# Rework of the hidden-layer squared-ReLU evacuation in the up projection: engine split, bank-release semaphores, scaling, and placement of the down-weight splits

A Trainium2 kernel in raw Bass, reviewed for correctness before it was run.

## The reference

~~~python
import numpy as np
import jax
import jax.numpy as jnp
def _softmax(x, axis=-1):
    return jax.nn.softmax(x, axis=axis)
def _gelu(x):
    return jax.nn.gelu(x, approximate=True)
def _silu(x):
    return jax.nn.silu(x)
def _sigmoid(x):
    return jax.nn.sigmoid(x)
def _layernorm(x, axis=-1, eps=1e-05):
    m = jnp.mean(x, axis=axis, keepdims=True)
    v = jnp.var(x, axis=axis, keepdims=True)
    return (x - m) / jnp.sqrt(v + eps)
def _scatter_add(tgt, idx, src, axis=0):
    return tgt.at[idx].add(src)
def _segment_sum(src, seg, n):
    return jax.ops.segment_sum(src, seg, n)
kernel_name = 'mk_flamingo_gated_d1_seqx_r4_b8ffee'
def setup_inputs(seed: int=0):
    np.random.seed(seed)
    _w = jnp.asarray
    def _rec_inputs():
        import jax
        import jax.numpy as jnp
        _rk = jax.random.key(seed)
        x = -0.0003929 + 0.9999 * jax.random.normal(jax.random.fold_in(_rk, 1), (16, 128, 1024), jnp.float32)
        _lenS = 128 - jax.random.randint(jax.random.fold_in(_rk, 7), (16,), 0, max(1, 128 // 4) + 1, jnp.int32)
        _lenS2 = 128 - jax.random.randint(jax.random.fold_in(_rk, 8), (16,), 0, max(1, 128 // 4) + 1, jnp.int32)
        _ctx_4096P = jax.random.normal(jax.random.fold_in(_rk, 11), (16, 16, 1024), jnp.float32)
        _ctx_4096c = jax.random.dirichlet(jax.random.fold_in(_rk, 511), 0.3 * jnp.ones((16,), jnp.float32), (16, 128))
        _ctx_4096t = jnp.einsum('bsk,bkd->bsd', _ctx_4096c, _ctx_4096P)
        _ctx_4096t = _ctx_4096t * jax.lax.rsqrt(jnp.mean(jnp.square(_ctx_4096t)) + 1e-12) * 0.953939
        ctx_4096 = 2.81802e-05 + 1.00001 * (_ctx_4096t + 0.3 * jax.random.normal(jax.random.fold_in(_rk, 611), (16, 128, 1024), jnp.float32))
        _g = jax.random.normal(jax.random.fold_in(_rk, 9001), (2, 1), jnp.float32)
        _g = jnp.sign(_g) * jnp.maximum(jnp.abs(_g), 1.0) + (_g == 0) * 1.0
        g_xattn = _g[0]
        g_ffn = _g[1]
        return (x, ctx_4096, g_xattn, g_ffn)
    x, ctx_4096, g_xattn, g_ffn = _rec_inputs()
    def _L0_xattn_setup():
        import jax, jax.numpy as jnp
        import numpy as np
        EPS = 1e-08
        def _cosine_sim(a, b):
            na = jnp.maximum(jnp.sqrt(jnp.sum(a * a, axis=1)), EPS)
            nb = jnp.maximum(jnp.sqrt(jnp.sum(b * b, axis=1)), EPS)
            return jnp.sum(a * b, axis=1) / (na * nb)
        key = jax.random.key(seed)
        k1, k2, k3 = jax.random.split(key, 3)
        B, C, T, O, K = (8, 128, 1024, 128, 3)
        feature = jax.random.normal(k1, (B, C, T), dtype=jnp.float32)
        embedding = jax.random.normal(k2, (B, C, T), dtype=jnp.float32)
        weight = jax.random.normal(k3, (O, C, K), dtype=jnp.float32) * 0.05
        return {'feature': feature, 'embedding': embedding, 'weight': weight}
    _L0_xattn_all = _L0_xattn_setup()
    _L0_xattn_in = {k: v for k, v in _L0_xattn_all.items() if k in ('weight',)}
    del _L0_xattn_all
    def _L0_ffn_setup():
        import jax, jax.numpy as jnp
        import numpy as np
        HID, INT, LAT, NE, K = (1024, 2048, 512, 8, 2)
        LN_EPS = 1e-05
        def _layernorm(x, gamma, beta):
            mu = jnp.mean(x, axis=-1, keepdims=True)
            var = jnp.var(x, axis=-1, keepdims=True)
            return (x - mu) * jax.lax.rsqrt(var + LN_EPS) * gamma + beta
        key = jax.random.key(seed)
        ks = jax.random.split(key, 8)
        s = lambda d: 1.0 / np.sqrt(d)
        return {'hidden_states': jax.random.normal(ks[0], (4, 512, HID), jnp.float32), 'gate_w': jax.random.normal(ks[1], (HID, NE), jnp.float32) * s(HID), 'up_w': jax.random.normal(ks[2], (HID, INT), jnp.float32) * s(HID), 'down_w': jax.random.normal(ks[3], (INT, HID), jnp.float32) * s(INT), 'fc1_w': jax.random.normal(ks[4], (HID, LAT), jnp.float32) * s(HID), 'fc2_w': jax.random.normal(ks[5], (LAT, HID), jnp.float32) * s(LAT), 'expert_w': jax.random.normal(ks[6], (LAT, LAT), jnp.float32), 'ln_gamma': jnp.ones((HID,), jnp.float32), 'ln_beta': jnp.zeros((HID,), jnp.float32)}
    _L0_ffn_all = _L0_ffn_setup()
    _L0_ffn_in = {k: v for k, v in _L0_ffn_all.items() if k in ('gate_w', 'up_w', 'down_w', 'fc1_w', 'fc2_w', 'expert_w', 'ln_gamma', 'ln_beta')}
    del _L0_ffn_all
    return {'x': x, 'ctx_4096': ctx_4096, 'g_xattn': g_xattn, 'g_ffn': g_ffn, 'L0_xattn_weight': _L0_xattn_in['weight'], 'L0_ffn_gate_w': _L0_ffn_in['gate_w'], 'L0_ffn_up_w': _L0_ffn_in['up_w'], 'L0_ffn_down_w': _L0_ffn_in['down_w'], 'L0_ffn_fc1_w': _L0_ffn_in['fc1_w'], 'L0_ffn_fc2_w': _L0_ffn_in['fc2_w'], 'L0_ffn_expert_w': _L0_ffn_in['expert_w'], 'L0_ffn_ln_gamma': _L0_ffn_in['ln_gamma'], 'L0_ffn_ln_beta': _L0_ffn_in['ln_beta']}
def reference(x, ctx_4096, g_xattn, g_ffn, L0_xattn_weight, L0_ffn_gate_w, L0_ffn_up_w, L0_ffn_down_w, L0_ffn_fc1_w, L0_ffn_fc2_w, L0_ffn_expert_w, L0_ffn_ln_gamma, L0_ffn_ln_beta):
    import jax
    import jax.numpy as jnp
    def _L0_xattn_ref(feature, embedding, weight):
        import jax, jax.numpy as jnp
        import numpy as np
        EPS = 1e-08
        def _cosine_sim(a, b):
            na = jnp.maximum(jnp.sqrt(jnp.sum(a * a, axis=1)), EPS)
            nb = jnp.maximum(jnp.sqrt(jnp.sum(b * b, axis=1)), EPS)
            return jnp.sum(a * b, axis=1) / (na * nb)
        B, C, T = feature.shape
        O = weight.shape[0]
        K = 3
        emb_l = jnp.pad(embedding[:, :, :-1], ((0, 0), (0, 0), (1, 0)))
        emb_r = jnp.pad(embedding[:, :, 1:], ((0, 0), (0, 0), (0, 1)))
        sim = jnp.stack([_cosine_sim(embedding, emb_l), _cosine_sim(embedding, embedding), _cosine_sim(embedding, emb_r)], axis=1)
        att = jnp.repeat(sim, C, axis=1)
        f_pad = jnp.pad(feature, ((0, 0), (0, 0), (1, 1)))
        inp_unf = jnp.stack([f_pad[:, :, k:k + T] for k in range(K)], axis=2)
        inp_unf = inp_unf.reshape(B, C * K, T)
        w_flat = weight.reshape(O, C * K)
        out = jnp.einsum('bit,oi->bot', inp_unf * att, w_flat)
        return out
    def _L0_ffn_ref(hidden_states, gate_w, up_w, down_w, fc1_w, fc2_w, expert_w, ln_gamma, ln_beta):
        import jax, jax.numpy as jnp
        import numpy as np
        HID, INT, LAT, NE, K = (1024, 2048, 512, 8, 2)
        LN_EPS = 1e-05
        def _layernorm(x, gamma, beta):
            mu = jnp.mean(x, axis=-1, keepdims=True)
            var = jnp.var(x, axis=-1, keepdims=True)
            return (x - mu) * jax.lax.rsqrt(var + LN_EPS) * gamma + beta
        logits = jnp.einsum('bsh,he->bse', hidden_states, gate_w)
        routing_weights, selected_experts = jax.lax.top_k(logits, K)
        h = jax.nn.relu(jnp.einsum('bsh,hi->bsi', hidden_states, up_w)) ** 2
        shared_out = jnp.einsum('bsi,ih->bsh', h, down_w)
        x_latent = jnp.einsum('bsh,hl->bsl', hidden_states, fc1_w)
        expert_out = jnp.einsum('bsl,lm->bsm', x_latent, expert_w)
        moe_out = expert_out * jnp.sum(routing_weights, axis=-1, keepdims=True)
        routed_out = jnp.einsum('bsl,lh->bsh', moe_out, fc2_w)
        return _layernorm(shared_out + routed_out, ln_gamma, ln_beta)
    x = x + jnp.tanh(g_xattn[0]) * _L0_xattn_ref(_layernorm(x, axis=-1), ctx_4096, L0_xattn_weight)
    x = x + jnp.tanh(g_ffn[0]) * _L0_ffn_ref(_layernorm(x, axis=-1), L0_ffn_gate_w, L0_ffn_up_w, L0_ffn_down_w, L0_ffn_fc1_w, L0_ffn_fc2_w, L0_ffn_expert_w, L0_ffn_ln_gamma, L0_ffn_ln_beta)
    return x
_drawn_inputs = setup_inputs
def setup_inputs(seed=0):
    import zlib
    import numpy as np
    out = dict(_drawn_inputs(seed))
    spreads = {'L0_ffn_ln_gamma': (1.0, 0.2), 'L0_ffn_ln_beta': (0.0, 0.1)}
    factors = {}
    for name, (base, spread) in spreads.items():
        noise = np.random.default_rng([zlib.crc32(name.encode()), seed]).standard_normal(out[name].shape)
        drawn = base * np.exp(spread * noise) if base else spread * noise
        out[name] = jnp.asarray(drawn.astype(out[name].dtype))
    for name, factor in factors.items():
        out[name] = (out[name] * factor).astype(out[name].dtype)
    return out
~~~

## The kernel before

This version passed the check below.

Parts that the change does not touch are left out, as marked.

~~~python
from contextlib import ExitStack
import concourse.bass as bass
from concourse import mybir
ALU = mybir.AluOpType
ACT = mybir.ActivationFunctionType
AX = mybir.AxisListType
F32 = mybir.dt.float32
F16 = mybir.dt.float16
BF16 = mybir.dt.bfloat16
I32 = mybir.dt.int32
P = 128
LN_EPS = 1e-5
COS_EPS = 1e-8
LOG_ACT = 10
LOG_W = 14
LAT_SHIFT = -15
HID_SHIFT = -45
WX, WG, WF1, WUP, W2E, WDN = range(6)
LO, HI = 0, 1
GROUP = 42
ORDER = [*(c for i in range(42) for c in (i, 43 + i, 86 + i)), 42, 85]
def flamingo_block(nc, x, ctx, g_xattn, g_ffn, w_xattn, w_gate, w_up, w_down, w_fc1, w_fc2,
                   w_expert, ln_gamma, ln_beta, out):
    B, C, T = x.shape
    IT = w_up.shape[1]
    LT = w_fc1.shape[1]
    NE = w_gate.shape[2]
    KB = T // P
    LAT = LT * P
    BB = 4
    NB = B // BB
    TOK = BB * C
    UT = LT + IT
    HALF = T // 2
    PAIR = TOK // 2
    G = 3
    NR = 4
    NSLOT = NR + G
    NT = T // P
    CTX = (NT + 1) * P
    D = B * T + 16
    S_IN = 16 * 2 * G
    T_ORDER = (2, 0, 1)
    with ExitStack() as es:
        def sb(name, shape, dt):
            return es.enter_context(nc.sbuf_tensor(name, shape, dt))
        def ps(name, shape):
            return es.enter_context(nc.psum_tensor(name, shape, F32))
        def sem(name):
            return es.enter_context(nc.semaphore(name))
        pair_dram = nc.dram_tensor("pair_scratch", (UT, P, 2 * KB * P), F16, kind="Internal").ap()
        sim_dram = nc.dram_tensor("sim_scratch", (G, D), F32, kind="Internal").ap()
# ... lines 53 to 67 left out
        hid = sb("hid", [P, IT * TOK], F32)
        hT = hid[:, :].bitcast(F16).rearrange("p (i s t) -> p i s t", i=IT, s=2)
        fc1_junk = hid[:, 0:2 * T].bitcast(BF16)
        squares = hid[:, 0:HALF].bitcast(BF16).rearrange("p (k i) -> p k i", k=KB)
# ... lines 72 to 78 left out
        bet = lgb[:, LT * TOK + T:]
        ring_f = sb("ring", [P, NR, T], F32)
        ring = ring_f[:, :, :].bitcast(F16).rearrange("p r (s k i) -> p r s k i", s=2, k=KB)
        home = sb("home", [P, BB, T], F32)
        work = sb("work", [P, 2, T], F32)
        ET = work[:, :, :].rearrange("p a (b l) -> p (a b) l", b=2)
# ... lines 85 to 90 left out
        f_buf = sb("f_buf", [P, T + 2], F32)
        hbuf = side_a[:, :].rearrange("p (b t) -> p b t", b=2)
        x_pair = sides_a[:, :].bitcast(F16).rearrange("p (k s i) -> p k s i", k=KB, s=2)
        ctx_first = [xT_f[:, CTX * j:CTX * j + CTX] for j in range(3)]\
# ... lines 95 to 97 left out
        U = [u_buf[:, :, :].bitcast(F16).rearrange("p g (s t) -> p g s t", s=2),
# ... lines 99 to 121 left out
        wp = sb("wp", [P, 8], F32)
        coef = sb("coef", [P, 8], F32)
        c_x, c_s, c_r, c_first = (coef[:, k:k + 1] for k in range(4))
        st = sb("st", [P, 3, 2, 6], F32)
        mv = sb("mv", [P, 3, 2], F32)
# ... lines 127 to 145 left out
        def slot(t):
            s = t % NSLOT
            return ring[:, s] if s < NR else slot_u[:, s - NR]
        const_rdy = sem("const_rdy")
        small_in, g_in, gb_in = sem("small_in"), sem("g_in"), sem("gb_in")
# ... lines 151 to 160 left out
        simrow_out, edge_out = sem("simrow_out"), sem("edge_out")
        ring_in = [sem(f"ring_in{k}") for k in range(NR)]
        slot_out = [sem(f"slot_out{k}") for k in range(NSLOT)]
        out_done = sem("out_done")
        tanh_rdy = sem("tanh_rdy")
        amax_rdy, amax_all, scale_rdy = sem("amax_rdy"), sem("amax_all"), sem("scale_rdy")
        wx_hi, wx_rdy, gate_hi, gate_w_rdy = sem("wx_hi"), sem("wx_rdy"), sem("gate_hi"), sem("gate_w_rdy")
        w2_done, w2_out, w2_rdy, w2_sq = sem("w2_done"), sem("w2_out"), sem("w2_rdy"), sem("w2_sq")
        w2_hi, w2_lo = sem("w2_hi"), sem("w2_lo")
        fc1_hi, fc1_rdy = sem("fc1_hi"), sem("fc1_rdy")
        stg_hi, stg_rdy = sem("stg_hi"), sem("stg_rdy")
        dn_sq, dn_hi = sem("dn_sq"), sem("dn_hi")
        dn_rdy = sem("dn_rdy")
        prod1, prod0, prod_used = sem("prod1"), sem("prod0"), sem("prod_used")
        s0_rdy, nrm_rdy, simo_rdy = sem("s0_rdy"), sem("nrm_rdy"), sem("simo_rdy")
        var_rdy = [sem(f"var_rdy{k}") for k in range(3)]
        std_rdy = [sem(f"std_rdy{k}") for k in range(3)]
        rs_rdy = [sem(f"rs_rdy{k}") for k in range(3)]
        f_rdy, t_rdy, f_hi, f_lo_v, f_lo_p = sem("f_rdy"), sem("t_rdy"), sem("f_hi"), sem("f_lo_v"), sem("f_lo_p")
        t_first = sem("t_first")
        p_done, comb = sem("p_done"), sem("comb")
        xn_rdy, tr_done, xt_hi, xt_rdy = sem("xn_rdy"), sem("tr_done"), sem("xt_hi"), sem("xt_rdy")
        xp_hi, xp_rdy, turn_begun, turned = sem("xp_hi"), sem("xp_rdy"), sem("turn_begun"), sem("turned")
        home_rdy = sem("home_rdy")
        up_done, up_evac = sem("up_done"), sem("up_evac")
        relu_rdy, sq_hid, h_hi, h_rdy = sem("relu_rdy"), sem("sq_hid"), sem("h_hi"), sem("h_rdy")
        l_hi = sem("l_hi")
        gate_done, rw_rdy = sem("gate_done"), sem("rw_rdy")
        s_done, r_done, s_evac, r_evac = sem("s_done"), sem("r_done"), sem("s_evac"), sem("r_evac")
        y_nrm, y_fin = sem("y_nrm"), sem("y_fin")
        r_half, nrm_half, fin_half = sem("r_half"), sem("nrm_half"), sem("fin_half")
        EARLY = NSLOT - NR
        W2_SPLIT = {8: (0, 1), 9: (1, 2), 12: (2, 3), 13: (3, 4)}
        DN_SQUARE = {1: (0,), 2: (1,), 3: (2,), 4: (3, 14), 5: (4, 15), 6: (5, 6), 7: (7, 8), 8: (9,), 9: (10,),
                     10: (11,), 11: (12, 13)}
        SQUARED = [c for t in sorted(DN_SQUARE) for c in DN_SQUARE[t]]
        DN_ROW = [2, 3, 4, 5, 6, 7, 2, 3, 4, 5, 6, 7, 4, 5]
        SUM_T, SCALE_T = 11, 13
        DN_SPLIT = {13: (0, 2), 14: (2, 4), 15: (4, 6), 16: (6, 8), 17: (8, 10), 18: (10, 12), 19: (12, 13)}
        DN_LATE = range(13, IT)
        SIM_T = (3, 6, 9, 12)
        SIM_FIRST = (4, 7, 9, 12)
        CTX_FIRST = {4: 1, 7: 2, 9: 3}
        COS_T = 13
        X_T = 8
        XATTN_AT, XATTN_FIRST = (5, 0, 0, 0), (12, 12, 10, 6)
        def out_of(t):
            return slot_out[t % NSLOT], 16 * (t // NSLOT + 1)
        def sims_loads(m, j):
            if isinstance(m, int) and m == 0:
                return S_IN
            return S_IN * m if j == 0 else S_IN * (G * m - G + j)
        def x_loads(m, j):
            return 16 * (2 * m - 1 + j // (BB - 1)) if j % (BB - 1) == 0 else 16 * m
        def s_of(m, j):
            return S_first[j % 3] if isinstance(m, int) and m == 0 else S_block[min(j, 1)]
        def s_sem(m, j):
            return sim_first[j] if isinstance(m, int) and m == 0 else sim_in[min(j, 1)]
        def b_of(m, j):
            return j % 2 if isinstance(m, int) and m == 0 else 0
        def dn_first(c):
            return hid[:, DN_ROW[c] * T:(DN_ROW[c] + 1) * T] if c < IT - 2 else dn_raw(c)
        def dn_raw(c):
            if c < IT - 2:
                return big[:, (c + 2) * T:(c + 3) * T]
            return lgb[:, LT * TOK + (c - IT + 2) * T:LT * TOK + (c - IT + 3) * T]
        block = es.enter_context(nc.Block())
        @block.sync
        def _(sp):
# ... lines 230 to 267 left out
            def load_tile(t):
                sp.dma_start(ring_f[:, t % NR, :].bitcast(F16), pair_dram[t]).then_inc(ring_in[t % NR], 16)
            def store_tile(t):
                sp.dma_start(pair_dram[t], slot(t).rearrange("p s k i -> p (s k i)"))\
# ... lines 272 to 310 left out
            def up_half(n, phase_a):
                m = n + 1
                for t in range(NR, UT):
                    sp.wait_ge(up_done, ahead(UT * n + t - NR + 1))
                    load_tile(t)
                    if t == NR:
                        store_out(n - 1, BB - 1)
                        if phase_a:
# ... lines 319 to 330 left out
            def down_half(n, phase_a, first=False):
                m = n + 1
                for j in range(BB):
# ... lines 334 to 338 left out
                    if j == 0:
                        tiles, rows = ahead(UT * m), ahead(IT * m)
                        sp.wait_ge(up_done, tiles)
                        sp.wait_ge(h_rdy, rows)
                        if first:
                            for s in range(NR):
                                sp.wait_ge(slot_out[s], 16 * ((UT - 1 - s) // NSLOT + 1))
                        load_x(m, 2)
                        load_sims(m, 1)
# ... lines 348 to 361 left out
                    if j == BB - 1:
                        load_tile(1)
                        sims_used(m, j)
                        for t in range(2, NR):
                            load_tile(t)
                        sp.wait_ge(home_rdy, ahead(q - BB))
# ... lines 368 to 518 left out
        def _(act):
# ... lines 520 to 525 left out
            def f_rows(m, j):
# ... lines 527 to 529 left out
                if first:
# ... lines 531 to 534 left out
                    act.activation(f, home[:, j, :], ACT.Identity, bias=rs_x[:, 1, j:j + 1],
                                   scale=rs_x[:, 0, j:j + 1]).then_inc(f_rdy, 1)
                else:
                    act.wait_ge(t_rdy, G * q)
                    act.activation(f, x_buf[j], ACT.Identity, bias=rs[:, LX, 1:2],
                                   scale=rs[:, LX, 0:1]).then_inc(f_rdy, 1)
            def f_his(m, j):
                q, b = BB * m + j, b_of(m, j)
                act.wait_ge(p_done, 2 * q)
                for n, k in enumerate(T_ORDER):
                    act.wait_ge(t_rdy, G * q + n + 1)
                    act.activation(U[b][:, k, 0, :], s_of(m, j)[k], ACT.Copy).then_inc(f_hi, 1)
            def x1_normal(m, j):
                first = isinstance(m, int) and m == 0
                act.wait_ge(rs_rdy[L1], BB * m + j + 1)
                act.activation(scr[j % 2 if first else 0], home[:, j, :] if first else x_buf[j],
                               ACT.Identity, bias=rs[:, L1, 1:2], scale=rs[:, L1, 0:1]).then_inc(xn_rdy, 1)
            def x_hi(m, j):
                act.drain()
                if not (isinstance(m, int) and BB * m + j == BB):
                    act.wait_ge(turned, 16 * (BB * (m - 1) + j))
                act.activation(x_pair[:, :, 0, :], scr[0].rearrange("p (k i) -> p k i", k=KB), ACT.Copy)\
                    .then_inc(xp_hi, 1)
            def first_xt_hi(j, h):
                act.wait_ge(tr_done, 2 * j + h + 1)
                act.activation(xT[:, 4 * h:4 * h + 4, 0, P * j:P * j + P],
                               turn_bank[h].rearrange("p (k t) -> p k t", k=4), ACT.Copy).then_inc(xt_hi, 1)
            def finish(n, j):
                q = BB * n + j
                std(LY, q)
                act.wait_ge(rs_rdy[LY], q + 1)
                act.activation(y[:, :], y[:, :], ACT.Identity, bias=rs[:, LY, 1:2],
                               scale=rs[:, LY, 0:1]).then_inc(y_nrm, 1)
            def take_s(n, j, phase_a):
                act.wait_ge(s_done, BB * n + j + 1)
                if not (isinstance(n, int) and BB * n + j == 0):
                    act.wait_ge(out_done, 16 * (BB * n + j))
                act.activation(y[:, :], psS[:, :], ACT.Copy, scale=c_s).then_inc(s_evac, 1)
            def up_half(n, phase_a, first=False):
                m = n + 1
                for t in range(UT):
                    act.wait_ge(up_done, UT * n + t + 1)
                    bank = up_bank[t % NR]
                    if t < LT:
                        act.activation(lat[:, t, 0, :], bank, ACT.Copy, scale=2.0 ** LAT_SHIFT)\
                            .then_inc(l_hi, 1)
                    else:
                        i = IT * n + t - LT
                        buf = hbuf[:, t % 2, :]
                        if t >= LT + 2:
                            act.wait_ge(h_rdy, i - 1)
                        act.activation(buf, bank, ACT.Relu, scale=2.0 ** HID_SHIFT).then_inc(relu_rdy, 1)
                    if first and EARLY + t < IT:
                        act.wait_ge(*out_of(t))
                        tile_hi(EARLY + t)
                    if first:
                        for c in range(*DN_SPLIT.get(t, (0, 0))):
                            dn_split_hi(c)
                    if t >= LT:
                        act.wait_ge(sq_hid, i + 1)
                        act.activation(hT[:, t - LT, 0, :], hbuf[:, t % 2, :], ACT.Copy).then_inc(h_hi, 1)
                    if phase_a and t == X_T:
                        std(LX, BB * m)
                        f_rows(m, 0)
                    if phase_a and t == COS_T:
                        norms(m)
                    if first:
                        for l in range(*W2_SPLIT.get(t, (0, 0))):
                            w2_split_hi(l)
                        for c in DN_SQUARE.get(t, ()):
                            act.wait_ge(dnsq_in[c] if c < IT - 2 else dnraw_in[c], 16)
                            act.activation(psP[:, 0:2, :], dn_first(c).rearrange("p (h t) -> p h t", h=2),
                                           ACT.Square, accum_out=fro[:, LT + c:LT + c + 1])
                            act.drain().then_inc(dn_sq, 1)
                    if first and t in CTX_FIRST:
                        act.wait_ge(prod_used, 2 * (BB + CTX_FIRST[t]))
                        act.dma_start(scr_a[:, :], ctx[BB + CTX_FIRST[t]]).then_inc(ctx_in, 16)
                if first:
                    for s in range(NR, NSLOT):
                        act.wait_ge(slot_out[s], 16 * ((UT - 1 - s) // NSLOT + 1))
                if phase_a:
                    f_his(m, 0)
            def w2_split_hi(l):
                act.wait_ge(scale_rdy, 4)
                if l >= 2:
                    act.wait_ge(w2_rdy, l - 1)
                act.activation(hi_tmp[:, l % 2, :], w2_raw[:, l, :], ACT.Copy, scale=wsc[:, W2E:W2E + 1])\
                    .then_inc(w2_hi, 1)
            def dn_split_hi(c):
                act.wait_ge(scale_rdy, 5)
                act.wait_ge(dnraw_in[c], 16)
                if c >= 2:
                    act.wait_ge(dn_rdy, c - 1)
                act.activation(dn[:, c, HI, :], dn_raw(c), ACT.Copy, scale=wsc[:, WDN:WDN + 1])\
                    .then_inc(dn_hi, 1)
            def tile_hi(it):
                act.activation(slot(LT + it)[:, 0], up_raw(it), ACT.Copy, scale=wsc[:, WUP:WUP + 1])\
                    .then_inc(stg_hi, 1)
            def down_half(n, phase_a, first=False):
                m = n + 1
                for j in range(BB):
                    if first and j == 0:
                        for c in DN_LATE:
                            dn_split_hi(c)
                    if phase_a:
                        if j < BB - 1:
# ... lines 641 to 653 left out
                if not phase_a:
                    std(LY, B - 1)
                    act.wait_ge(rs_rdy[LY], B)
                    for h in range(2):
                        yh = y[:, HALF * h:HALF * h + HALF]
                        act.activation(yh, yh, ACT.Identity, bias=rs[:, LY, 1:2], scale=rs[:, LY, 0:1])\
                            .then_inc(nrm_half, 1)
                    for h in range(2):
# ... lines 662 to 664 left out
            def up_square(it):
                act.wait_ge(upraw_in[it // 2], 16)
                act.drain()
                act.activation(squares, up_raw(it), ACT.Square, accum_out=nmx[:, it:it + 1])
            def w2_evac(l):
                act.wait_ge(w2_done, l + 1)
                if l == 2:
                    act.wait_ge(prod_used, 2 * BB)
                act.activation(w2_raw[:, l, :], (psS if l % 2 == 0 else psR)[:, :], ACT.Copy)\
                    .then_inc(w2_out, 1)
            def w2_squares(l):
                act.drain()
                act.activation(squares.rearrange("p k i -> p (k i)"), w2_raw[:, l, :], ACT.Square,
                               accum_out=fro[:, l:l + 1])
                act.drain().then_inc(w2_sq, 1)
            def ctx_squares(j):
                act.wait_ge(prod1, j + 1)
                act.activation(ctx_first[j], ctx_first[j], ACT.Square).then_inc(prod0, 1)
            act.dma_start(g_col[:, 0:1], g_xattn.rearrange("(a b) -> a b", a=1).broadcast_to([P, 1]))\
                .then_inc(g_in, 16)
# ... lines 685 to 698 left out
            act.wait_ge(scale_rdy, 1)
            act.activation(wx[:, :, 0, :], wx_raw.rearrange("p (g o) -> p g o", g=G), ACT.Copy,
                           scale=wsc[:, WX:WX + 1]).then_inc(wx_hi, 1)
            act.activation(gate[:, :, 0:NE], gate_raw, ACT.Copy, scale=wsc[:, WG:WG + 1]).then_inc(gate_hi, 1)
            act.wait_ge(f1_in, 16)
            act.activation(fc1_junk, fc1_flat, ACT.Square, accum_out=amx[:, WF1:WF1 + 1])
            act.drain().then_inc(amax_rdy, 1)
            w2_evac(2)
# ... lines 707 to 714 left out
            for t in range(LT):
                act.activation(slot(t)[:, 0], fc1_raw[:, t], ACT.Copy, scale=wsc[:, WF1:WF1 + 1])\
                    .then_inc(fc1_hi, 1)
            first_xt_hi(0, 0)
# ... lines 719 to 753 left out
        def _(dve):
            def half_stats(k, src, h):
                dve.bn_stats(st[:, k, h, :], src[:, HALF * h:HALF * h + HALF])
            def stats(k, src, mvk, sdk, halves=(0, 1)):
# ... lines 758 to 761 left out
                dve.drain()
                dve.tensor_scalar(sdk[:, 0:1], mvk[:, 1:2], LN_EPS, None, ALU.add).then_inc(var_rdy[k], 1)
            def scale_bias(k, q, scale, mvk, sdk, rsk):
                dve.wait_ge(std_rdy[k], q + 1)
                dve.reciprocal(sdk[:, 2:3], sdk[:, 1:2])
# ... lines 767 to 770 left out
                dve.drain()
                dve.tensor_scalar(rsk[:, 0:1], sdk[:, 2:3], sdk[:, 3:4], scale, ALU.mult, ALU.mult)
                dve.drain()
                dve.tensor_scalar(rsk[:, 1:2], mvk[:, 0:1], rsk[:, 0:1], -1.0, ALU.mult, ALU.mult)
                dve.drain().then_inc(rs_rdy[k], 1)
            def normalise(k, q, src, scale, halves=(0, 1)):
                stats(k, src, mv[:, k, :], sd[:, k, :], halves)
                scale_bias(k, q, scale, mv[:, k, :], sd[:, k, :], rs[:, k, :])
            def sums(m, j):
                first = isinstance(m, int) and m == 0
# ... lines 781 to 789 left out
            def cosines(m):
                dve.drain().then_inc(s0_rdy, 1)
                dve.wait_ge(nrm_rdy, m + 1)
                a, b, c = nrm[:, :, :], nt[:, 0], nt[:, 1]
                dve.tensor_scalar(a, a, COS_EPS, None, ALU.max)
                dve.drain()
                dve.reciprocal(b, a)
# ... lines 797 to 800 left out
                dve.drain()
                dve.tensor_scalar(a, a, 0.5, COS_EPS, ALU.mult, ALU.max)
                dve.drain()
                dve.tensor_tensor(nt[:, 0, :, 0:NT], nrm[:, :, 0:NT], nrm[:, :, 1:NT + 1], ALU.mult)
# ... lines 805 to 848 left out
            def x_stats_first():
# ... lines 850 to 857 left out
                v, s, r, c = (sd_x[:, k, :] for k in range(4))
                dve.tensor_scalar(v, mv_x[:, :, 1], LN_EPS, None, ALU.add)
                dve.drain().then_inc(var_rdy[LX], BB)
                dve.wait_ge(std_rdy[LX], BB)
# ... lines 862 to 884 left out
            def pow2(lo, hi, src, mult, add):
                dve.tensor_scalar(src, src, 2.0 ** -80, None, ALU.max)
                dve.drain()
                dve.tensor_scalar(wexp[:, lo:hi], src.bitcast(I32), mult, add, ALU.mult, ALU.add)
                dve.drain()
                dve.tensor_scalar(wsc[:, lo:hi].bitcast(I32), wexp[:, lo:hi], -2.0 ** 23,
                                  (254 + LOG_W) * 2.0 ** 23, ALU.mult, ALU.add)
                dve.tensor_scalar(wp[:, lo:hi].bitcast(I32), wexp[:, lo:hi], 2.0 ** 23, None, ALU.mult)
                dve.drain()
            def take_r(n, j):
# ... lines 895 to 902 left out
            def routing(n):
# ... lines 904 to 909 left out
                for j in range(BB):
                    dve.max(top[:, j, :], lg[:, j, :])
                dve.drain()
                dve.tensor_tensor(rw[:, :], top[:, :, 0], top[:, :, 1], ALU.add)
                dve.drain()
                dve.tensor_scalar(rw[:, :], rw[:, :], c_r, None, ALU.mult)
                dve.drain()
            def w2_split_lo(l):
                dve.wait_ge(w2_hi, l + 1)
                dve.scalar_tensor_tensor(out=w2[:, l, LO, :], in0=w2_raw[:, l, :], scalar=wsc[:, W2E:W2E + 1],
                                         in1=hi_tmp[:, l % 2, :], op0=ALU.mult, op1=ALU.subtract)\
                    .then_inc(w2_lo, 1)
            def dn_lo(c):
                dve.wait_ge(dn_hi, c + 1)
                dve.scalar_tensor_tensor(out=dn[:, c, LO, :], in0=dn_raw(c), scalar=wsc[:, WDN:WDN + 1],
                                         in1=dn[:, c, HI, :], op0=ALU.mult, op1=ALU.subtract)\
                    .then_inc(dn_rdy, 1)
            def tile_lo(it):
                dve.wait_ge(stg_hi, it + 1)
                dve.scalar_tensor_tensor(out=slot(LT + it)[:, 1], in0=up_raw(it), scalar=wsc[:, WUP:WUP + 1],
                                         in1=slot(LT + it)[:, 0], op0=ALU.mult, op1=ALU.subtract)\
                    .then_inc(stg_rdy, 1)
            def norm_sum(k, c0, c1):
                dve.tensor_reduce(amx[:, k:k + 1], fro[:, c0:c1], AX.X, ALU.add)
                dve.drain().then_inc(amax_rdy, 1)
            def norm_scale(k, turn):
                dve.wait_ge(amax_all, turn)
                dve.tensor_copy(amr[:, k:k + 1], norm_at[k])
                dve.drain()
                pow2(k, k + 1, amr[:, k:k + 1], 2.0 ** -24, 63.5)
            def down_scale():
                norm_scale(WDN, 5)
                dve.tensor_scalar(coef[:, 4:5], wp[:, WUP:WUP + 1], wp[:, WUP:WUP + 1],
                                  wp[:, WDN:WDN + 1], ALU.mult, ALU.mult)
                dve.drain()
                dve.tensor_scalar(c_s, coef[:, 4:5], 2.0 ** -17, None, ALU.mult)
                dve.drain().then_inc(scale_rdy, 1)
            def up_half(n, phase_a, first=False):
                m = n + 1
                for t in range(UT):
                    bank = up_bank[t % NR]
                    if t < LT:
                        dve.wait_ge(l_hi, LT * n + t + 1)
                        dve.scalar_tensor_tensor(out=lat[:, t, 1, :], in0=bank, scalar=2.0 ** LAT_SHIFT,
                                                 in1=lat[:, t, 0, :], op0=ALU.mult, op1=ALU.subtract)\
                            .then_inc(up_evac, 1)
                    else:
                        i = IT * n + t - LT
                        dve.wait_ge(relu_rdy, i + 1)
                        dve.scalar_tensor_tensor(out=hbuf[:, t % 2, :], in0=bank, scalar=0.0,
                                                 in1=hbuf[:, t % 2, :], op0=ALU.max, op1=ALU.mult)
                        dve.drain().then_inc(up_evac, 1)
                        dve.drain().then_inc(sq_hid, 1)
                    for j in range(BB if phase_a else 0):
                        if t == (SIM_FIRST if first else SIM_T)[j]:
                            sums(m, j)
                    if first and EARLY + t < IT:
                        tile_lo(EARLY + t)
                    if first and t == SCALE_T:
                        down_scale()
                    if first:
                        for c in range(*DN_SPLIT.get(t, (0, 0))):
                            dn_lo(c)
                    if t >= LT:
                        dve.wait_ge(h_hi, i + 1)
                        dve.tensor_tensor(hT[:, t - LT, 1, :], hbuf[:, t % 2, :], hT[:, t - LT, 0, :],
                                          ALU.subtract).then_inc(h_rdy, 1)
                    if phase_a and t == X_T:
                        x_stats(m, 0)
                    if phase_a and t == COS_T:
                        cosines(m)
                    if first and t == SUM_T:
                        dve.wait_ge(dn_sq, IT)
                        norm_sum(WDN, LT, LT + IT)
                    if first:
                        for l in range(*W2_SPLIT.get(t, (0, 0))):
                            w2_split_lo(l)
                routing(n)
                if phase_a:
                    f_los(m, 0)
            def down_half(n, phase_a, first=False):
                m = n + 1
                for j in range(BB):
                    if first and j == 0:
                        for c in DN_LATE:
                            dn_lo(c)
                    if phase_a:
                        if j < BB - 1:
                            x_stats(m, j + 1)
                        combine(m, j)
                        x_lo(m, j)
                        if j < BB - 1:
# ... lines 1002 to 1029 left out
            dve.wait_ge(small_in, 32)
            dve.tensor_reduce(amx[:, WX:WX + 1], wx_raw, AX.X, ALU.max, apply_absolute_value=True)
            dve.tensor_reduce(amx[:, WG:WG + 1], gate_raw, AX.XY, ALU.max, apply_absolute_value=True)
            dve.drain().then_inc(amax_rdy, 1)
            dve.wait_ge(amax_all, 1)
# ... lines 1035 to 1039 left out
            dve.tensor_scalar(c_x, wp[:, WX:WX + 1], th[:, 0:1], 2.0 ** -(LOG_ACT + LOG_W), ALU.mult, ALU.mult)
            dve.tensor_scalar(c_first, th[:, 0:1], 2.0 ** -LOG_ACT, None, ALU.mult)
            dve.drain()
            dve.wait_ge(wx_hi, 1)
# ... lines 1044 to 1069 left out
            dve.wait_ge(amax_all, 3)
            dve.tensor_reduce(amr[:, WUP:WUP + 1], norm_at[WUP], AX.X, ALU.max)
            dve.drain()
            pow2(WUP, WUP + 1, amr[:, WUP:WUP + 1], 2.0 ** -24, 63.5)
# ... lines 1074 to 1078 left out
            norm_scale(W2E, 4)
            dve.tensor_scalar(coef[:, 5:6], wp[:, WF1:WF1 + 1], wp[:, W2E:W2E + 1], wp[:, WG:WG + 1],
                              ALU.mult, ALU.mult)
            dve.drain()
            dve.tensor_scalar(c_r, coef[:, 5:6], 2.0 ** -(2 * LOG_ACT + 3 * LOG_W + LAT_SHIFT), None, ALU.mult)
            dve.drain().then_inc(scale_rdy, 1)
            up_half(0, True, first=True)
# ... lines 1086 to 1092 left out
        def _(pe):
# ... lines 1094 to 1119 left out
                                       U_first[j % 2][:, k, HALF * h:HALF * h + HALF], start=(n == 0), stop=(n == G - 1))
                    mm.then_inc(p_done, 1)
            def turn_first(j, h):
                if h == 0:
                    pe.wait_ge(xn_rdy, j + 1)
                if j > 0:
                    pe.wait_ge(xt_rdy, 2 * (j - 1) + h + 1)
                else:
                    pe.wait_ge(scale_rdy, h + 1)
                for k in range(4):
                    mm = pe.transpose(turn_bank[h][:, P * k:P * k + P],
                                      scr[j % 2][:, P * (4 * h + k):P * (4 * h + k) + P], ident[:, :])
                mm.then_inc(tr_done, 1)
            def tile(rows, t, cols):
                for k in range(KB):
                    for a, b in ((0, 0), (0, 1), (1, 0)):
                        mm = pe.matmul(up_bank[t % NR][:, cols], rows[:, a, k, :], xT[:, k, b, cols],
                                       start=(k == 0 and a == 0 and b == 0), stop=(k == KB - 1 and a == 1),
                                       skip_group_check=True)
                return mm
            def first_up_half():
                pe.wait_ge(xt_rdy, 2 * BB)
                for t in range(LT):
                    tile(slot(t), t, slice(PAIR, TOK)).then_inc(up_done, 1)
                    if t == 0:
                        norm_over_rows(WUP, IT, 3)
                norm_over_rows(W2E, 1, 4)
                for t in range(LT, UT):
                    pe.wait_ge(stg_rdy, t - LT + 1)
                    pe.wait_ge(up_evac, t - NR + 1)
                    tile(slot(t), t, slice(0, TOK)).then_inc(up_done, 1)
                    if t == SCALE_T + 1:
                        norm_over_rows(WDN, 1, 5)
                gates(0)
            def up_half(n):
                pe.wait_ge(turned, 16 * BB * n)
                for t in range(UT):
                    pe.wait_ge(ring_in[t % NR], 16 * ((n - 1) * (UT // NR) + t // NR + 1))
                    if t >= NR:
                        pe.wait_ge(up_evac, UT * n + t - NR + 1)
                    else:
                        pe.wait_ge(s_evac if t < 2 else r_evac, BB * n)
                    tile(ring[:, t % NR], t, slice(0, TOK)).then_inc(up_done, 1)
                gates(n)
            def gates(n):
                if not (isinstance(n, int) and n == 0):
                    pe.wait_ge(rw_rdy, n)
                for j in range(BB):
                    c0 = 128 + 2 * NE * j
                    for k in range(KB):
                        pe.matmul(psM[:, c0:c0 + 2 * NE], xT[:, k, 0, P * j:P * j + P], gate[:, k, :],
                                  start=(k == 0), stop=False, skip_group_check=True)
                        mm = pe.matmul(psM[:, c0:c0 + NE], xT[:, k, 1, P * j:P * j + P], gate[:, k, 0:NE],
                                       start=False, stop=(k == KB - 1), skip_group_check=True)
                mm.then_inc(gate_done, 1)
            def shared(j, i0, i1, first=False):
                mm = None
                for i in range(i0, i1):
                    if first:
                        pe.wait_ge(dn_rdy, i + 1)
                    for a, b in ((0, HI), (0, LO), (1, HI)):
                        for h in range(2):
                            mm = pe.matmul(psS[:, HALF * h:HALF * h + HALF], hT[:, i, a, P * j:P * j + P],
                                           dn[:, i, b, HALF * h:HALF * h + HALF],
                                           start=(i == 0 and a == 0 and b == HI),
                                           stop=(i == IT - 1 and a == 1))
                return mm
            def routed(j, l0, l1, halves=(0, 1)):
                for l in range(l0, l1):
                    for a, b in ((0, HI), (0, LO), (1, HI)):
                        for h in halves:
                            mm = pe.matmul(psR[:, HALF * h:HALF * h + HALF], lat[:, l, a, P * j:P * j + P],
                                           w2[:, l, b, HALF * h:HALF * h + HALF],
                                           start=(l == 0 and a == 0 and b == HI),
                                           stop=(l == LT - 1 and a == 1))
                return mm
            def down_half(n, phase_a, first=False):
                m = n + 1
                for j in range(BB):
                    q = BB * n + j
                    if j == 0:
                        pe.wait_ge(up_evac, UT * (n + 1) - 2)
                        pe.wait_ge(h_rdy, IT * (n + 1) - 2)
                        if first:
                            pe.wait_ge(w2_rdy, LT)
                    else:
                        pe.wait_ge(s_evac, q)
                    done = 0
                    if phase_a:
                        done = (XATTN_FIRST if first else XATTN_AT)[j]
                        shared(j, 0, done, first and j == 0)
                        xattn(m, j)
                    if j == 0:
                        shared(j, done, IT - 2, first)
                        done = IT - 2
                        pe.wait_ge(h_rdy, IT * (n + 1))
                    shared(j, done, IT, first and j == 0).then_inc(s_done, 1)
                    if j > 0:
                        pe.wait_ge(r_evac, q)
                    else:
                        pe.wait_ge(up_evac, UT * (n + 1))
                    if not phase_a and j == BB - 1:
                        for h in range(2):
                            routed(j, 0, LT, (h,)).then_inc(r_half, 1)
                        continue
                    routed(j, 0, LT).then_inc(r_done, 1)
            def expert_fc2(l):
                pe.wait_ge(e_in, 16)
                pe.wait_ge(f2_in, 16)
                if l >= 2:
                    pe.wait_ge(w2_out, l - 1)
                acc = psS if l % 2 == 0 else psR
                for k in range(LT):
                    for h in range(2):
                        mm = pe.matmul(acc[:, HALF * h:HALF * h + HALF], ET[:, k, P * l:P * l + P],
                                       fc2_raw[:, k, HALF * h:HALF * h + HALF],
                                       start=(k == 0), stop=(k == LT - 1))
                mm.then_inc(w2_done, 1)
            pe.wait_ge(const_rdy, 1)
            expert_fc2(0)
            expert_fc2(1)
# ... lines 1241 to 1276 left out
def kernel(**inputs):
# ... lines 1278 to 1282 left out
    B, C, T = x.shape
    spots = np.arange(P)[:, None] * (T // P) + np.arange(T // P + 1)
    ctx_rows = np.pad(ctx, ((0, 0), (0, 0), (0, 1))).transpose(0, 2, 1)[:, spots].reshape(B, P, -1)
    laid = {
# ... lines 1287 to 1302 left out
    for name in laid:
        a = np.ascontiguousarray(laid[name])
        arrays[f"in_{name}"] = a
        args.append(nc.dram_tensor(f"in_{name}", a.shape, mybir.dt.from_np(a.dtype), kind="ExternalInput").ap())
    out = nc.dram_tensor("out_rows", tuple(x.shape), F32, kind="ExternalOutput").ap()
# ... lines 1308 to 1311 left out
~~~

## The change

The hidden activation is now evacuated from PSUM by one ScalarE Relu, which frees the bank at once. ScalarE then squares the SBUF copy straight into the fp16 high half, and VectorE squares it in fp32 to form the low half. Bank release is split into `lat_evac` for the latent tiles and `up_evac` for the hidden tiles, which removes a ScalarE–VectorE round trip per tile. The power-of-two scales are adjusted to match. The down-weight splits move behind the hidden work, with more of them deferred to the first down half, where TensorE now waits for hidden rows one at a time.

~~~diff
--- before.py
+++ after.py
@@ -13,9 +13,9 @@
 COS_EPS = 1e-8
 LOG_ACT = 10
 LOG_W = 14
 LAT_SHIFT = -15
-HID_SHIFT = -45
+HID_SHIFT = -23
 WX, WG, WF1, WUP, W2E, WDN = range(6)
 LO, HI = 0, 1
 GROUP = 42
 ORDER = [*(c for i in range(42) for c in (i, 43 + i, 86 + i)), 42, 85]
@@ -181,10 +181,10 @@
         p_done, comb = sem("p_done"), sem("comb")
         xn_rdy, tr_done, xt_hi, xt_rdy = sem("xn_rdy"), sem("tr_done"), sem("xt_hi"), sem("xt_rdy")
         xp_hi, xp_rdy, turn_begun, turned = sem("xp_hi"), sem("xp_rdy"), sem("turn_begun"), sem("turned")
         home_rdy = sem("home_rdy")
-        up_done, up_evac = sem("up_done"), sem("up_evac")
-        relu_rdy, sq_hid, h_hi, h_rdy = sem("relu_rdy"), sem("sq_hid"), sem("h_hi"), sem("h_rdy")
+        up_done, lat_evac, up_evac = sem("up_done"), sem("lat_evac"), sem("up_evac")
+        h_hi, h_rdy = sem("h_hi"), sem("h_rdy")
         l_hi = sem("l_hi")
         gate_done, rw_rdy = sem("gate_done"), sem("rw_rdy")
         s_done, r_done, s_evac, r_evac = sem("s_done"), sem("r_done"), sem("s_evac"), sem("r_evac")
         y_nrm, y_fin = sem("y_nrm"), sem("y_fin")
@@ -195,16 +195,16 @@
                      10: (11,), 11: (12, 13)}
         SQUARED = [c for t in sorted(DN_SQUARE) for c in DN_SQUARE[t]]
         DN_ROW = [2, 3, 4, 5, 6, 7, 2, 3, 4, 5, 6, 7, 4, 5]
         SUM_T, SCALE_T = 11, 13
-        DN_SPLIT = {13: (0, 2), 14: (2, 4), 15: (4, 6), 16: (6, 8), 17: (8, 10), 18: (10, 12), 19: (12, 13)}
-        DN_LATE = range(13, IT)
+        DN_SPLIT = {13: (0, 2), 14: (2, 4), 15: (4, 6), 16: (6, 8), 17: (8, 10)}
+        DN_LATE = range(10, IT)
         SIM_T = (3, 6, 9, 12)
         SIM_FIRST = (4, 7, 9, 12)
         CTX_FIRST = {4: 1, 7: 2, 9: 3}
         COS_T = 13
         X_T = 8
-        XATTN_AT, XATTN_FIRST = (5, 0, 0, 0), (12, 12, 10, 6)
+        XATTN_AT, XATTN_FIRST = (5, 0, 0, 0), (10, 12, 10, 6)
         def out_of(t):
             return slot_out[t % NSLOT], 16 * (t // NSLOT + 1)
         def sims_loads(m, j):
             if isinstance(m, int) and m == 0:
@@ -582,18 +582,15 @@
                         i = IT * n + t - LT
                         buf = hbuf[:, t % 2, :]
                         if t >= LT + 2:
                             act.wait_ge(h_rdy, i - 1)
-                        act.activation(buf, bank, ACT.Relu, scale=2.0 ** HID_SHIFT).then_inc(relu_rdy, 1)
+                        act.activation(buf, bank, ACT.Relu, scale=2.0 ** HID_SHIFT).then_inc(up_evac, 1)
                     if first and EARLY + t < IT:
                         act.wait_ge(*out_of(t))
                         tile_hi(EARLY + t)
-                    if first:
-                        for c in range(*DN_SPLIT.get(t, (0, 0))):
-                            dn_split_hi(c)
                     if t >= LT:
-                        act.wait_ge(sq_hid, i + 1)
-                        act.activation(hT[:, t - LT, 0, :], hbuf[:, t % 2, :], ACT.Copy).then_inc(h_hi, 1)
+                        act.drain()
+                        act.activation(hT[:, t - LT, 0, :], hbuf[:, t % 2, :], ACT.Square).then_inc(h_hi, 1)
                     if phase_a and t == X_T:
                         std(LX, BB * m)
                         f_rows(m, 0)
                     if phase_a and t == COS_T:
@@ -605,8 +602,10 @@
                             act.wait_ge(dnsq_in[c] if c < IT - 2 else dnraw_in[c], 16)
                             act.activation(psP[:, 0:2, :], dn_first(c).rearrange("p (h t) -> p h t", h=2),
                                            ACT.Square, accum_out=fro[:, LT + c:LT + c + 1])
                             act.drain().then_inc(dn_sq, 1)
+                        for c in range(*DN_SPLIT.get(t, (0, 0))):
+                            dn_split_hi(c)
                     if first and t in CTX_FIRST:
                         act.wait_ge(prod_used, 2 * (BB + CTX_FIRST[t]))
                         act.dma_start(scr_a[:, :], ctx[BB + CTX_FIRST[t]]).then_inc(ctx_in, 16)
                 if first:
@@ -941,9 +940,9 @@
                 norm_scale(WDN, 5)
                 dve.tensor_scalar(coef[:, 4:5], wp[:, WUP:WUP + 1], wp[:, WUP:WUP + 1],
                                   wp[:, WDN:WDN + 1], ALU.mult, ALU.mult)
                 dve.drain()
-                dve.tensor_scalar(c_s, coef[:, 4:5], 2.0 ** -17, None, ALU.mult)
+                dve.tensor_scalar(c_s, coef[:, 4:5], 2.0 ** -16, None, ALU.mult)
                 dve.drain().then_inc(scale_rdy, 1)
             def up_half(n, phase_a, first=False):
                 m = n + 1
                 for t in range(UT):
@@ -951,34 +950,31 @@
                     if t < LT:
                         dve.wait_ge(l_hi, LT * n + t + 1)
                         dve.scalar_tensor_tensor(out=lat[:, t, 1, :], in0=bank, scalar=2.0 ** LAT_SHIFT,
                                                  in1=lat[:, t, 0, :], op0=ALU.mult, op1=ALU.subtract)\
-                            .then_inc(up_evac, 1)
+                            .then_inc(lat_evac, 1)
                     else:
                         i = IT * n + t - LT
-                        dve.wait_ge(relu_rdy, i + 1)
-                        dve.scalar_tensor_tensor(out=hbuf[:, t % 2, :], in0=bank, scalar=0.0,
-                                                 in1=hbuf[:, t % 2, :], op0=ALU.max, op1=ALU.mult)
-                        dve.drain().then_inc(up_evac, 1)
-                        dve.drain().then_inc(sq_hid, 1)
+                        dve.wait_ge(h_hi, i + 1)
+                        dve.tensor_tensor(hbuf[:, t % 2, :], hbuf[:, t % 2, :], hbuf[:, t % 2, :], ALU.mult)
                     for j in range(BB if phase_a else 0):
                         if t == (SIM_FIRST if first else SIM_T)[j]:
                             sums(m, j)
                     if first and EARLY + t < IT:
                         tile_lo(EARLY + t)
-                    if first and t == SCALE_T:
-                        down_scale()
-                    if first:
-                        for c in range(*DN_SPLIT.get(t, (0, 0))):
-                            dn_lo(c)
                     if t >= LT:
-                        dve.wait_ge(h_hi, i + 1)
+                        dve.drain()
                         dve.tensor_tensor(hT[:, t - LT, 1, :], hbuf[:, t % 2, :], hT[:, t - LT, 0, :],
                                           ALU.subtract).then_inc(h_rdy, 1)
                     if phase_a and t == X_T:
                         x_stats(m, 0)
+                    if first and t == SCALE_T:
+                        down_scale()
                     if phase_a and t == COS_T:
                         cosines(m)
+                    if first:
+                        for c in range(*DN_SPLIT.get(t, (0, 0))):
+                            dn_lo(c)
                     if first and t == SUM_T:
                         dve.wait_ge(dn_sq, IT)
                         norm_sum(WDN, LT, LT + IT)
                     if first:
@@ -1136,8 +1132,13 @@
                         mm = pe.matmul(up_bank[t % NR][:, cols], rows[:, a, k, :], xT[:, k, b, cols],
                                        start=(k == 0 and a == 0 and b == 0), stop=(k == KB - 1 and a == 1),
                                        skip_group_check=True)
                 return mm
+            def bank_free(n, t):
+                if t < NR + LT:
+                    pe.wait_ge(lat_evac, LT * n + t - NR + 1)
+                else:
+                    pe.wait_ge(up_evac, IT * n + t - NR - LT + 1)
             def first_up_half():
                 pe.wait_ge(xt_rdy, 2 * BB)
                 for t in range(LT):
                     tile(slot(t), t, slice(PAIR, TOK)).then_inc(up_done, 1)
@@ -1145,9 +1146,9 @@
                         norm_over_rows(WUP, IT, 3)
                 norm_over_rows(W2E, 1, 4)
                 for t in range(LT, UT):
                     pe.wait_ge(stg_rdy, t - LT + 1)
-                    pe.wait_ge(up_evac, t - NR + 1)
+                    bank_free(0, t)
                     tile(slot(t), t, slice(0, TOK)).then_inc(up_done, 1)
                     if t == SCALE_T + 1:
                         norm_over_rows(WDN, 1, 5)
                 gates(0)
@@ -1155,9 +1156,9 @@
                 pe.wait_ge(turned, 16 * BB * n)
                 for t in range(UT):
                     pe.wait_ge(ring_in[t % NR], 16 * ((n - 1) * (UT // NR) + t // NR + 1))
                     if t >= NR:
-                        pe.wait_ge(up_evac, UT * n + t - NR + 1)
+                        bank_free(n, t)
                     else:
                         pe.wait_ge(s_evac if t < 2 else r_evac, BB * n)
                     tile(ring[:, t % NR], t, slice(0, TOK)).then_inc(up_done, 1)
                 gates(n)
@@ -1175,8 +1176,9 @@
             def shared(j, i0, i1, first=False):
                 mm = None
                 for i in range(i0, i1):
                     if first:
+                        pe.wait_ge(h_rdy, i + 1)
                         pe.wait_ge(dn_rdy, i + 1)
                     for a, b in ((0, HI), (0, LO), (1, HI)):
                         for h in range(2):
                             mm = pe.matmul(psS[:, HALF * h:HALF * h + HALF], hT[:, i, a, P * j:P * j + P],
@@ -1197,12 +1199,13 @@
                 m = n + 1
                 for j in range(BB):
                     q = BB * n + j
                     if j == 0:
-                        pe.wait_ge(up_evac, UT * (n + 1) - 2)
-                        pe.wait_ge(h_rdy, IT * (n + 1) - 2)
+                        pe.wait_ge(up_evac, IT * (n + 1) - 2)
                         if first:
                             pe.wait_ge(w2_rdy, LT)
+                        else:
+                            pe.wait_ge(h_rdy, IT * (n + 1) - 2)
                     else:
                         pe.wait_ge(s_evac, q)
                     done = 0
                     if phase_a:
@@ -1216,9 +1219,9 @@
                     shared(j, done, IT, first and j == 0).then_inc(s_done, 1)
                     if j > 0:
                         pe.wait_ge(r_evac, q)
                     else:
-                        pe.wait_ge(up_evac, UT * (n + 1))
+                        pe.wait_ge(up_evac, IT * (n + 1))
                     if not phase_a and j == BB - 1:
                         for h in range(2):
                             routed(j, 0, LT, (h,)).then_inc(r_half, 1)
                         continue
~~~

## The check

The check is the build for the chip, then a run in the instruction-level simulator with its race detector on. The run must end, and the outputs must be finite and agree with the reference within bounds. The ways it can end:

A. it passes
B. a data race: two accesses to the same memory (SBUF, PSUM or DRAM) that nothing orders, a PSUM bank conflict among them
C. a semaphore race: a wait that different increments can meet, or an increment or clear that is not ordered with a wait and can change what the wait sees
D. deadlock or hang: instructions wait on each other for ever, whether the build finds the cycle, the simulator stops, or the run times out
E. NaN or inf turns up in an output or on the way
F. wrong values: finite, but they differ from the reference by more than the check allows
G. a read of memory that was never written or still holds another tile's data, or an access out of bounds
H. the build refuses the kernel: no space, an operand or instruction that the hardware rules do not allow, or a check of the builder such as low-precision accumulation
I. the chip stops the program with an error

## The review, before the run

Numbers used: LT=4, IT=16, UT=20, NR=4, NSLOT=7. Some parts of the file are not shown. The visible uses of the renamed semaphores are consistent.

**Bank release.** `bank_free` was checked at its edges.
- t=4 waits `lat_evac >= 4n+1` and t=7 waits `4n+4`. These are the VectorE reads of tiles 0 to 3.
- t=8 waits `up_evac >= 16n+1`, the Relu of tile 4 in the same bank. t=19 waits `16n+12`, the Relu of tile 15.
- VectorE no longer reads hidden banks, so the Relu is their only reader.
- In `down_half`, `IT*(n+1)-2` covers tiles up to 17 (banks 0 and 1, psS), and `IT*(n+1)` covers psR.
- `lat` low halves are covered because TensorE waited for `lat_evac` 4n+4 at t=7.
- Each semaphore has one incrementing engine: `up_evac` and `h_hi` ScalarE, `lat_evac` and `h_rdy` VectorE.

**hbuf.**
- Relu and Square are separated by `act.drain()`.
- VectorE's in-place multiply waits `h_hi >= i+1`, so Square has finished reading.
- `dve.drain()` stands before the subtract.
- Relu at t+2 waits `h_rdy >= i-1`, which is the subtract of two rows earlier.
- Across halves, TensorE's `h_rdy` and `turned` waits precede the next `up_done`.
- `x_hi` comes after `x1_normal`, which waits for `rs_rdy[L1]`. VectorE increments that after its last row.

**Lost ordering (least trusted).** Formerly `up_evac` told TensorE how far VectorE had got, and `sq_hid` told ScalarE.
- The sharp case is `gates(0)` writing psM, if `norm_at[WDN]`, which `down_scale` reads on VectorE, lies in that bank. The Trainium skill's PSUM page makes same-bank, same-quadrant access by two engines an error.
- `h_rdy` at t=13 is now incremented before `down_scale`, so that path proves nothing.
- ScalarE at t=13 runs `dn_split_hi(0)`, which waits `scale_rdy` 5. Its t=15 Relu gives `up_evac` 12, and TensorE waits for that before tile 19 and the gates. The order survives.
- The same `scale_rdy` wait orders the writes of dn rows 0 and 1 after VectorE's `tile_lo(15)` at t=12.

**Aliasing in hid.** hid row r holds hT rows 2r and 2r+1. The last squares of chunks 12 and 13 (rows 4 and 5) are at t=11. hT row 8 is written at t=12 and row 10 at t=14. Drains follow each square.

**Deadlock.**
- At t=13 VectorE runs low half, `down_scale`, `cosines`, `dn_lo(0,1)`, `w2_split_lo(3)`. ScalarE runs Square, `norms`, `w2_split_hi(3)`, `dn_split_hi(0,1)`. Each wait meets an earlier step on the other side.
- `w2_split_hi(3)` needs `w2_rdy >= 2`, from splits begun at t=8 and t=9.
- `down_scale` needs TensorE's t=14 norm. Tile 14 needs only `up_evac >= 7` and `stg_rdy >= 11`.
- `sums` now sits behind `h_hi`. The only ScalarE wait between Relu and Square is `out_of(t)`, a store of an older tile. The `CTX_FIRST` wait on `prod_used` comes after Square.
- By t=17, ten down chunks are done, matching `XATTN_FIRST[0]=10`. `DN_LATE` covers 10 to 15 on both engines with no gap, before `combine` needs `p_done`.
- `dn_split_hi(c)` overwrites raw chunk c-2 only after `dn_rdy >= c-1`.

**First down half.** The bulk `h_rdy` wait is replaced by `h_rdy >= i+1` inside `shared`. All 16 rows are waited for at j=0, so later j need none. Other halves keep the bulk wait.

**Numerics.** The old hidden scale was 2^-45. The new one is (2^-23)^2 = 2^-46, and `c_s` goes from 2^-17 to 2^-16, which restores it exactly. A worst-case accumulator near 2^29 squares to about 2^12, inside fp16. The low half is the fp32 square minus the stored high half, so the split absorbs fp16 rounding of the high half.

**Build.** No visible reference to `relu_rdy` or `sq_hid` remains. One semaphore fewer is used, and the operand shapes are the old ones.

Chances: A 0.86, B 0.05, C 0.01, D 0.03, E 0.005, F 0.025, G 0.005, H 0.01, I 0.005.

Forecast: A

## The result

The version passed the check. It also gave the right result on a Trainium2 chip.

## An earlier try

An earlier version of this change deadlocked:

~~~text
DeadlockException: Deadlock detected!
simulate(): machine quiescent with 44 timeline(s) still parked — deadlock:
  core 0 I-1324: parked on SemWait { wait: SyncWait { sync_type: semaphore, id: 201, ant_name: Some("s0_rdy"), wait_mode: sem_ge_imm, wait_value: Some(2), wait_reg: None }, receive_overhead_ns: 8 }
  core 0 I-1326: parked on DeviceAcquire { device: Engine { engine: Activation, component: WAIT_STAGE }, role: OTHER, parts: DeviceParts { mask: 65535, mode: 0 } }
  core 0 I-193: parked on SemWait { wait: SyncWait { sync_type: semaphore, id: 203, ant_name: Some("simo_rdy"), wait_mode: sem_ge_imm, wait_value: Some(2), wait_reg: None }, receive_overhead_ns: 0 }
  core 0 I-2380: parked on SemWait { wait: SyncWait { sync_type: semaphore, id: 196, ant_name: Some("dn_hi"), wait_mode: sem_ge_imm, wait_value: Some(1), wait_reg: None }, receive_overhead_ns: 7 }
  core 0 I-2382: parked on DeviceAcquire { device: Engine { engine: DVE, component: WAIT_STAGE }, role: OTHER, parts: DeviceParts { mask: 65535, mode: 0 } }
  core 0 I-2383: parked on DeviceAcquire { device: Engine { engine: DVE, component: WAIT_STAGE }, role: OTHER, parts: DeviceParts { mask: 65535, mode: 0 } }
[cut]
~~~

From that version to this one:

~~~diff
--- before.py
+++ after.py
@@ -963,23 +963,23 @@
                         tile_lo(EARLY + t)
                     if t >= LT:
                         dve.drain()
                         dve.tensor_tensor(hT[:, t - LT, 1, :], hbuf[:, t % 2, :], hT[:, t - LT, 0, :],
                                           ALU.subtract).then_inc(h_rdy, 1)
                     if phase_a and t == X_T:
                         x_stats(m, 0)
                     if first and t == SCALE_T:
                         down_scale()
+                    if phase_a and t == COS_T:
+                        cosines(m)
                     if first:
                         for c in range(*DN_SPLIT.get(t, (0, 0))):
                             dn_lo(c)
-                    if phase_a and t == COS_T:
-                        cosines(m)
                     if first and t == SUM_T:
                         dve.wait_ge(dn_sq, IT)
                         norm_sum(WDN, LT, LT + IT)
                     if first:
                         for l in range(*W2_SPLIT.get(t, (0, 0))):
                             w2_split_lo(l)
                 routing(n)
                 if phase_a:
                     f_los(m, 0)
~~~

## Which parts matter

Each of these was run through the same check:

- the change without its part at lines 1179 to 1220 (from `pe.wait_ge(dn_rdy, i + 1)`) of the kernel before: deadlocked ("DeadlockException: Deadlock detected! / simulate(): machine quiescent with 12 timeline(s) still parked — deadlock: /   core 0 I-1436: parked on SemWait { wait: SyncWait { sync_type: semaphore, id: 205, ant_name: Some("var_rdy1"), wait_mode: sem_ge_imm, wait_value: Some(5), wait_reg: None }, receive_overhead_ns: 8 }")

## Why

**Order of the two split loops at t=13.** `COS_T`, `SCALE_T` and the first entry of `DN_SPLIT` all fall on t=13, so this trip is where the engines meet.
- ScalarE order: Square, then `norms(m)`, then `w2_split_hi(3)`, then `dn_split_hi(0)` and `dn_split_hi(1)`.
- VectorE order: low half, `down_scale()`, `cosines(m)`, then `dn_lo(0)` and `dn_lo(1)`.

In the earlier try the `dn_lo` loop stood before `cosines(m)`. `dn_lo(0)` waits for `dn_hi` 1, which `dn_split_hi(0)` raises after `norms(m)` in ScalarE's code. The increment of `s0_rdy` is the first statement of `cosines(m)`, which stood after `dn_lo(0)` in VectorE's code. The tool shows both of these waits parked, among others: `s0_rdy` at value 2 and `dn_hi` at value 1. Each engine therefore waited for a step that the other had placed after its own wait. The body of `norms` is left out, so its wait on `s0_rdy` is read from the tool text. Swapping those two VectorE blocks is the whole difference to this version, which passes.

**Semaphore counts on TensorE.** `up_evac` now counts only hidden Relus, 16 in the first up half, and `lat_evac` counts the four latent tiles. The first down half waits `up_evac` for `IT * (n + 1) - 2` = 14, which frees psS, and later for 16, which frees psR. With the part at lines 1179 to 1220 left out, TensorE's old wait asks for `UT * (n + 1) - 2` = 18. That wait stands before all of TensorE's work in the down half and before the next up tiles, whose Relus alone would raise `up_evac` further. That run deadlocked. The one line printed shows a wait on `var_rdy1` at 5, not TensorE's own wait, so the count of 16 against 18 is an inference from the code.

**PSUM banks.** `bank_free(n, t)` waits for the last reader of tile t-4: VectorE's low half for t=4 to 7, and the Relu for t=8 to 19. VectorE no longer reads hidden banks, so the Relu's completion is enough. A count one too small would let TensorE write a bank still being read (not run).

**hbuf.** `act.drain()` separates Relu from Square. `dve.wait_ge(h_hi, i + 1)` keeps VectorE's in-place multiply behind the Square that reads the same buffer. `dve.drain()` separates the multiply from the subtract. The Relu two rows later waits `act.wait_ge(h_rdy, i - 1)`. Waiting for `up_evac` in place of `h_hi` would let the multiply overwrite Square's input (not run).

**hT rows.** In the first down half `shared` waits `pe.wait_ge(h_rdy, i + 1)` row by row at j=0, in place of the bulk wait. The `dn_rdy` wait beside it points the same way: `dn_lo(i)` stands after row i's subtract in VectorE's code, with drains between, so there the `h_rdy` wait may cover an order that `dn_rdy` already gives (not run). Later down halves have no `dn_rdy` wait and keep the bulk wait.

**Numbers.** The hidden value was scaled by 2^-45 and is now scaled by (2^-23)² = 2^-46. `c_s` goes from 2^-17 to 2^-16, so the product is unchanged. Leaving `c_s` alone would halve the shared part against the routed part, which the layer norm cannot undo (not run). The low half is the fp32 square minus the stored fp16 high half, so it takes up the rounding of the high half.

**Not settled.** The left-out part held both the corrected counts and the per-row `h_rdy` wait, so no run shows whether the per-row form is needed in itself. No run separates the move of `XATTN_FIRST[0]` to 10 or the new `DN_LATE`. Whether `down_scale` and `gates(0)` touch the same bank depends on where `norm_at[WDN]` lies, which is in left-out lines.

## On a chip

The version was also run on a Trainium2 chip and gave the right result, so for this program a chip run is already shown. Whether it is faster there is not shown. The Trainium skill's PSUM page says that two engines in the same bank and quadrant at the same time raise an error and can return wrong data, so one clean run supports the bank order but does not prove it for every timing.

## The review in hindsight

The forecast was right. The deciding step was the deadlock item for t=13, which listed both engines' steps in code order (`down_scale, cosines, dn_lo(0,1)` against `norms, w2_split_hi(3), dn_split_hi(0,1)`) and found that "Each wait meets an earlier step on the other side." The earlier try differs in exactly this order and deadlocked on it, so the check was aimed at a real hazard.

The recount of `up_evac` as `IT*(n+1)-2` and `IT*(n+1)` was the other check that mattered, since the version without the part that holds those counts deadlocked.

The place named as least trusted, `gates(0)` against VectorE's read in `down_scale`, was closed by a chain through `scale_rdy` 5 and the twelfth `up_evac`. The pass is consistent with it, but no run isolates it.

One small gap: "A worst-case accumulator near 2^29" is stated without a derivation. It matches 2^10 for activations, 2^14 for weights and 2^5 for the square root of 1024. The safer argument against overflow is that the new scale is half of one that already passed.

## What to carry to other kernels

When work is moved within a trip on one of two engines that hand results to each other, write out both engines' steps for the trip where they meet and check that the two never each wait for a step that the other has placed after its own wait; here one swapped pair was the difference between a deadlock and a pass. When a semaphore comes to count fewer events, recompute every wait on it from the new number of increments, including waits in other phases. A TensorE hunk left at the old counts deadlocked.
